# Attention B: value product and output projection moved from split float32r operands to plain fp32 matmuls, with the thread start times retuned

A Trainium2 kernel in raw Bass, reviewed for correctness before it was run.

## The reference

~~~python
import numpy as np
import jax
import jax.numpy as jnp
def _softmax(x, axis=-1):
    return jax.nn.softmax(x, axis=axis)
def _gelu(x):
    return jax.nn.gelu(x, approximate=True)
def _silu(x):
    return jax.nn.silu(x)
def _sigmoid(x):
    return jax.nn.sigmoid(x)
def _layernorm(x, axis=-1, eps=1e-05):
    m = jnp.mean(x, axis=axis, keepdims=True)
    v = jnp.var(x, axis=axis, keepdims=True)
    return (x - m) / jnp.sqrt(v + eps)
def _scatter_add(tgt, idx, src, axis=0):
    return tgt.at[idx].add(src)
def _segment_sum(src, seg, n):
    return jax.ops.segment_sum(src, seg, n)
kernel_name = 'mk_hybrid_d1_jaxref_r8_ac2b22'
def setup_inputs(seed: int=0):
    np.random.seed(seed)
    _w = jnp.asarray
    def _L0_attn_a_setup():
        import jax, jax.numpy as jnp
        import numpy as np
        DIM = 128
        DIM_HEADS = 128
        HEADS = 8
        DHEAD = DIM_HEADS // HEADS
        EPS = 1e-06
        def _l2norm(t, axis=-1):
            n = jnp.sqrt(jnp.sum(t * t, axis=axis, keepdims=True))
            return t / jnp.maximum(n, 1e-12)
        key = jax.random.key(seed)
        k1, k2, k3 = jax.random.split(key, 3)
        x = jax.random.normal(k1, (8, 512, DIM), dtype=jnp.float32)
        norm_weight = jnp.ones((DIM,), dtype=jnp.float32)
        w_qkv = jax.random.normal(k2, (3 * DIM_HEADS, DIM), dtype=jnp.float32) * (1.0 / np.sqrt(DIM))
        temperature = jnp.zeros((HEADS, 1, 1), dtype=jnp.float32)
        w_out = jax.random.normal(k3, (DIM, DIM_HEADS), dtype=jnp.float32) * (1.0 / np.sqrt(DIM_HEADS))
        return {'x': x, 'norm_weight': norm_weight, 'w_qkv': w_qkv, 'temperature': temperature, 'w_out': w_out}
    _L0_attn_a_in = _L0_attn_a_setup()
    def _L0_attn_b_setup():
        import jax, jax.numpy as jnp
        import numpy as np
        SPS_AMPLIFY = 1.5
        SPS_DAMPEN = 0.3
        SPS_DEEP_QUESTION = 0.1
        SPS_EXCLAIM = 0.85
        SPS_QUESTION = 0.25
        SPS_SUPER_EXCLAIM = 0.95
        B, S, D = (4, 256, 128)
        NUM_HEADS = 16
        HEAD_DIM = D // NUM_HEADS
        SCALE = HEAD_DIM ** (-0.5)
        def sps_pro(x):
            xn = jax.nn.sigmoid(x)
            mult = jnp.where(xn > SPS_SUPER_EXCLAIM, 2.0, jnp.where(xn > SPS_EXCLAIM, SPS_AMPLIFY, jnp.where(xn < SPS_DEEP_QUESTION, 0.1, jnp.where(xn < SPS_QUESTION, SPS_DAMPEN, 1.0))))
            return x * mult
        key = jax.random.key(seed)
        k0, k1, k2, k3, k4 = jax.random.split(key, 5)
        s = 1.0 / np.sqrt(D)
        return {'x': jax.random.normal(k0, (B, S, D), dtype=jnp.float32), 'W_qkv': jax.random.uniform(k1, (D, 3 * D), dtype=jnp.float32, minval=-s, maxval=s), 'b_qkv': jax.random.uniform(k2, (3 * D,), dtype=jnp.float32, minval=-s, maxval=s), 'W_proj': jax.random.uniform(k3, (D, D), dtype=jnp.float32, minval=-s, maxval=s), 'b_proj': jax.random.uniform(k4, (D,), dtype=jnp.float32, minval=-s, maxval=s)}
    _L0_attn_b_in = _L0_attn_b_setup()
    def _L0_ffn_setup():
        import jax, jax.numpy as jnp
        import numpy as np
        B, S, H, E, I, MAX_K, A_HID = (2, 256, 128, 8, 336, 6, 50)
        key = jax.random.key(seed)
        ks = jax.random.split(key, 10)
        sc = 0.02
        return {'hidden_states': jax.random.normal(ks[0], (B, S, H), dtype=jnp.float32), 'router_w': jax.random.normal(ks[1], (E, H), dtype=jnp.float32) * sc, 'actor_w1': jax.random.normal(ks[2], (A_HID, H), dtype=jnp.float32) * sc, 'actor_b1': jnp.zeros((A_HID,), dtype=jnp.float32), 'actor_w2': jax.random.normal(ks[3], (MAX_K, A_HID), dtype=jnp.float32) * sc, 'actor_b2': jnp.zeros((MAX_K,), dtype=jnp.float32), 'gate_w': jax.random.normal(ks[4], (E, I, H), dtype=jnp.float32) * sc, 'up_w': jax.random.normal(ks[5], (E, I, H), dtype=jnp.float32) * sc, 'down_w': jax.random.normal(ks[6], (E, H, I), dtype=jnp.float32) * sc}
    _L0_ffn_in = _L0_ffn_setup()
    _d = {'L0_attn_a_x': _L0_attn_a_in['x'], 'L0_attn_a_norm_weight': _L0_attn_a_in['norm_weight'], 'L0_attn_a_w_qkv': _L0_attn_a_in['w_qkv'], 'L0_attn_a_temperature': _L0_attn_a_in['temperature'], 'L0_attn_a_w_out': _L0_attn_a_in['w_out'], 'L0_attn_b_W_qkv': _L0_attn_b_in['W_qkv'], 'L0_attn_b_b_qkv': _L0_attn_b_in['b_qkv'], 'L0_attn_b_W_proj': _L0_attn_b_in['W_proj'], 'L0_attn_b_b_proj': _L0_attn_b_in['b_proj'], 'L0_ffn_router_w': _L0_ffn_in['router_w'], 'L0_ffn_actor_w1': _L0_ffn_in['actor_w1'], 'L0_ffn_actor_b1': _L0_ffn_in['actor_b1'], 'L0_ffn_actor_w2': _L0_ffn_in['actor_w2'], 'L0_ffn_actor_b2': _L0_ffn_in['actor_b2'], 'L0_ffn_gate_w': _L0_ffn_in['gate_w'], 'L0_ffn_up_w': _L0_ffn_in['up_w'], 'L0_ffn_down_w': _L0_ffn_in['down_w']}
    _x0 = _d['L0_attn_a_x']
    _d['L0_attn_a_x'] = jax.random.normal(jax.random.fold_in(jax.random.key(seed), 1), (4, 512, 128), dtype=_x0.dtype)
    del _x0
    return _d
def reference(L0_attn_a_x, L0_attn_a_norm_weight, L0_attn_a_w_qkv, L0_attn_a_temperature, L0_attn_a_w_out, L0_attn_b_W_qkv, L0_attn_b_b_qkv, L0_attn_b_W_proj, L0_attn_b_b_proj, L0_ffn_router_w, L0_ffn_actor_w1, L0_ffn_actor_b1, L0_ffn_actor_w2, L0_ffn_actor_b2, L0_ffn_gate_w, L0_ffn_up_w, L0_ffn_down_w):
    def _L0_attn_a_ref(x, norm_weight, w_qkv, temperature, w_out):
        import jax, jax.numpy as jnp
        import numpy as np
        DIM = 128
        DIM_HEADS = 128
        HEADS = 8
        DHEAD = DIM_HEADS // HEADS
        EPS = 1e-06
        def _l2norm(t, axis=-1):
            n = jnp.sqrt(jnp.sum(t * t, axis=axis, keepdims=True))
            return t / jnp.maximum(n, 1e-12)
        b, n, _ = x.shape
        ms = jnp.mean(x * x, axis=-1, keepdims=True)
        xn = x * jax.lax.rsqrt(ms + EPS) * norm_weight
        qkv = jnp.einsum('bnc,oc->bno', xn, w_qkv)
        qkv = qkv.reshape(b, n, 3, HEADS, DHEAD).transpose(2, 0, 3, 4, 1)
        q, k, v = (qkv[0], qkv[1], qkv[2])
        q = _l2norm(q)
        k = _l2norm(k)
        q = q * jnp.exp(temperature)
        sim = jnp.einsum('bhin,bhjn->bhij', q, k)
        attn = jax.nn.softmax(sim, axis=-1)
        out = jnp.einsum('bhij,bhjn->bhin', attn, v)
        out = out.transpose(0, 3, 1, 2).reshape(b, n, HEADS * DHEAD)
        return jnp.einsum('bnc,oc->bno', out, w_out)
    def _L0_attn_b_ref(x, W_qkv, b_qkv, W_proj, b_proj):
        import jax, jax.numpy as jnp
        import numpy as np
        SPS_AMPLIFY = 1.5
        SPS_DAMPEN = 0.3
        SPS_DEEP_QUESTION = 0.1
        SPS_EXCLAIM = 0.85
        SPS_QUESTION = 0.25
        SPS_SUPER_EXCLAIM = 0.95
        B, S, D = (4, 256, 128)
        NUM_HEADS = 16
        HEAD_DIM = D // NUM_HEADS
        SCALE = HEAD_DIM ** (-0.5)
        def sps_pro(x):
            xn = jax.nn.sigmoid(x)
            mult = jnp.where(xn > SPS_SUPER_EXCLAIM, 2.0, jnp.where(xn > SPS_EXCLAIM, SPS_AMPLIFY, jnp.where(xn < SPS_DEEP_QUESTION, 0.1, jnp.where(xn < SPS_QUESTION, SPS_DAMPEN, 1.0))))
            return x * mult
        qkv = jnp.einsum('bsd,de->bse', x, W_qkv) + b_qkv
        q, k, v = jnp.split(qkv, 3, axis=-1)
        attn = jnp.einsum('bsd,btd->bst', q, k) * SCALE
        attn = sps_pro(attn)
        attn = jax.nn.softmax(attn, axis=-1)
        out = jnp.einsum('bst,btd->bsd', attn, v)
        out = jnp.einsum('bsd,de->bse', out, W_proj) + b_proj
        return out
    def _L0_ffn_ref(hidden_states, router_w, actor_w1, actor_b1, actor_w2, actor_b2, gate_w, up_w, down_w):
        import jax, jax.numpy as jnp
        import numpy as np
        B, S, H, E, I, MAX_K, A_HID = (2, 256, 128, 8, 336, 6, 50)
        probs = jax.nn.softmax(jnp.einsum('bsh,eh->bse', hidden_states, router_w).astype(jnp.float32), axis=-1)
        a_h = jax.nn.gelu(jnp.einsum('bsh,ah->bsa', hidden_states, actor_w1) + actor_b1)
        actor_logits = jnp.clip(jnp.einsum('bsa,ka->bsk', a_h, actor_w2) + actor_b2, -30.0, 30.0)
        sampled_k = jnp.argmax(actor_logits, axis=-1) + 1
        order = jnp.argsort(-probs, axis=-1)
        rank = jnp.argsort(order, axis=-1)
        mask = rank < sampled_k[..., None]
        scores = jnp.where(mask, probs, 0.0).astype(hidden_states.dtype)
        out = jnp.zeros_like(hidden_states)
        for e in range(E):
            g = jnp.einsum('bsh,ih->bsi', hidden_states, gate_w[e])
            u = jnp.einsum('bsh,ih->bsi', hidden_states, up_w[e])
            y = jnp.einsum('bsi,hi->bsh', jax.nn.silu(g) * u, down_w[e])
            out = out + scores[..., e:e + 1] * y
        return out
    x = L0_attn_a_x
    x = x + _L0_attn_a_ref(_layernorm(x, axis=-1), L0_attn_a_norm_weight, L0_attn_a_w_qkv, L0_attn_a_temperature, L0_attn_a_w_out)
    x = x + _L0_ffn_ref(_layernorm(x, axis=-1), L0_ffn_router_w, L0_ffn_actor_w1, L0_ffn_actor_b1, L0_ffn_actor_w2, L0_ffn_actor_b2, L0_ffn_gate_w, L0_ffn_up_w, L0_ffn_down_w)
    x = x + _L0_attn_b_ref(_layernorm(x, axis=-1), L0_attn_b_W_qkv, L0_attn_b_b_qkv, L0_attn_b_W_proj, L0_attn_b_b_proj)
    x = x + _L0_ffn_ref(_layernorm(x, axis=-1), L0_ffn_router_w, L0_ffn_actor_w1, L0_ffn_actor_b1, L0_ffn_actor_w2, L0_ffn_actor_b2, L0_ffn_gate_w, L0_ffn_up_w, L0_ffn_down_w)
    return x
_drawn_inputs = setup_inputs
def setup_inputs(seed=0):
    import zlib
    import numpy as np
    out = dict(_drawn_inputs(seed))
    spreads = {'L0_attn_a_norm_weight': (1.0, 0.2),
     'L0_attn_a_temperature': (0.0, 0.8),
     'L0_ffn_actor_b1': (0.0, 0.8),
     'L0_ffn_actor_b2': (0.0, 0.8)}
    factors = {'L0_ffn_router_w': 8.0,
     'L0_ffn_actor_w1': 8.0,
     'L0_ffn_actor_w2': 8.0,
     'L0_ffn_gate_w': 8.0,
     'L0_ffn_up_w': 8.0,
     'L0_ffn_down_w': 8.0}
    for name, (base, spread) in spreads.items():
        noise = np.random.default_rng([zlib.crc32(name.encode()), seed]).standard_normal(out[name].shape)
        drawn = base * np.exp(spread * noise) if base else spread * noise
        out[name] = jnp.asarray(drawn.astype(out[name].dtype))
    for name, factor in factors.items():
        out[name] = (out[name] * factor).astype(out[name].dtype)
    return out
~~~

## The kernel before

This version passed the check below.

Parts that the change does not touch are left out, as marked.

~~~python
from contextlib import ExitStack
import concourse.bass as bass
from concourse import mybir
F32 = mybir.dt.float32
F32R = mybir.dt.float32r
BF16 = mybir.dt.bfloat16
ALU = mybir.AluOpType
ACT = mybir.ActivationFunctionType
AX_X = mybir.AxisListType.X
P = 128
NB = 4
T = 512
NT = T // P
D = 128
H, DH = 8, 16
E, I, CH = 8, 336, 21
KMAX, AH = 6, 50
LN_EPS, RMS_EPS = 1e-5, 1e-6
B_SCALE = 8 ** -0.5 / 10
X10, X25, X85, X95 = (-2.1972245773362196, -1.0986122886681098, 1.7346010553881064, 2.9444389791664403)
HL_LAG = 2
LAG = 4
NSL, NT2 = 2, 4
WCH = 3
WCOLS = WCH * P
NSTAGE = 6
NEG = -1e30
C_QKV, C_OUT, C_BQKV, C_BPROJ, C_ROUTER, C_ACTOR = 0, 384, 512, 896, 1024, 1032
C_ALL = C_ACTOR + P
A_STEPS = [(0, "stats"), (1, "xn"), (3, "xT"), (5, "aqk", 0), (6, "aqk", 1), (8, "av"), (9, "asim"), (10, "ass"),
           (11, "ascale"), (13, "asT"), (14, "amax"), (15, "aexp"), (17, "aT"), (19, "aav"), (21, "y")]
BEXP_AT = ((19, 0), (19, 1), (27, 2), (27, 3))
B_STEPS = ([(0, "stats"), (1, "xn"), (3, "xT"), (4, "xl"), (6, "bqk", 0), (7, "bqk", 1), (7, "bqkl", 0), (8, "bqkl", 1)]
           + [(10 + 4 * i, "bs", i) for i in range(NT)]
           + [(11 + 4 * i + part, "bsp", i, part) for i in range(NT) for part in range(4)]
           + [(15, "bv"), (17, "bvl"), *[(at, "bexp", i) for at, i in BEXP_AT]]
           + [(30 + j, "bpl", j) for j in range(NT)] + [(29 + j, "bpT", j) for j in range(NT)]
           + [(32, "bo", 0), (34, "bo", 1), (35, "bol"), (37, "by"), (38, "byx")])
B_EVERY = 21
A_STARTS = (-42, -30, 0, 18)
F_STEPS = [(0, "stats"), (1, "xn"), (3, "xT"), (4, "xl"), (6, "route"), (7, "rexp"), (7, "inner", 0), (8, "inner", 1),
           (9, "rsum"), (10, "rrank"), (10, "tanh"), (11, "gelu"), (13, "act"), (14, "actk"), (16, "sbc")]
GU_AFTER = {("tanh", 0): 0, ("act", 0): 1}
SHIFTS = 1
F_AHEAD = 21
TURNS = dict(xT=1, aqk=1, av=1, asim=1, asT=1, aT=1, aav=1, y=1, route=2, act=1, sbc=1, yT=1,
             bqk=1, bv=1, bs=1, bpT=1, bo=1, by=1)
FREED_BY = dict(asim="ascale", asT="amax", act="actk", bpT="bpl", bo="bol", by="byx")
COST = dict(stats=(0, 0, 1.2), xn=(0, 0, 1.1), xT=(.4, .5, 0), xl=(0, 0, .6), aqk=(.9, 1, 0), av=(.9, .5, 0),
            asim=(1.3, 0, 0), ass=(0, 0, .1), ascale=(0, 0, .3), asT=(.1, 0, 0), amax=(0, 0, .5), aexp=(0, 3, 0),
            aT=(.1, .2, .1), aav=(.9, .5, 0), y=(.9, 0, .6), route=(2, 1.1, .3), rexp=(0, 2.7, 0),
            rsum=(0, 0, 1.3), rrank=(0, 0, 1.1), tanh=(0, .5, 0), gelu=(0, 0, .6), act=(.9, 0, 0), actk=(0, 0, 1.3),
            sbc=(.4, .5, 0), yT=(.4, 0, .6), bqk=(.7, 1, 0), bqkl=(0, 0, 0), bs=(.7, .5, 0), bsp=(0, 0, .9),
            bv=(.7, 0, .6), bvl=(0, 0, .3), bexp=(0, 1.2, 0), bpT=(.4, .5, 0), bpl=(0, 0, .6), bo=(1.3, .3, 0),
            bol=(0, 0, .6), by=(.7, 0, 0), byx=(0, 0, 1.4))
DEBT = 1.0
def thread(kind, b, steps, start):
    norm = ("stats", "xn", "xT", "xl")
    return [start, [(s[0], (s[1], kind, b) if s[1] in norm else (s[1], b) + s[2:])
                    for s in sorted(steps, key=lambda v: v[0])], 0]
def needs(s):
    kind, b = s[0], s[-1] if s[0] in ("stats", "xn", "xT", "xl") else s[1]
    prev = b - 1
    if kind == "stats":
        return {"A": [], "F": [("y", b) if b < NB else ("byx", b - NB)], "B": [("yT", b)]}[s[1]]
    if kind == "xT" and s[1] == "A":
        return [("av", prev)]
    if kind in ("xT", "xl") and s[1] == "B":
        return [("bv", prev)]
    if kind == "yT":
        return [("down", CH * (b + 1) - 1)]
    return {"aqk": [("asim", prev)], "av": [("aav", prev)], "aexp": [("aT", prev)], "ascale": [("asT", prev), ("amax", prev)],
            "ass": [("ascale", prev)], "aT": [("aav", prev)], "aav": [("y", prev)], "amax": [("aexp", prev)],
            "bqk": [("bs", prev, NT - 1)], "bs": [("bpT", prev, NT - 1)], "bvl": [("bo", prev, 1)],
            "bv": [("bvl", prev)], "bpT": [("bo", prev, 1)], "bexp": [("byx", prev), ("bsp", b, s[-1], 3)], "bo": [("by", prev)],
            "route": [("act", prev)], "rsum": [("actk", prev)], "actk": [("sbc", prev)]}.get(kind, [])
def plan():
    last = CH * 2 * NB
    threads = [thread("F", n, F_STEPS, CH * n - F_AHEAD) for n in range(2 * NB)]
    threads += [[CH * (n + 1) + 3, [(0, ("yT", n))], 0] for n in range(2 * NB - 1)]
    threads += [thread("B", b, B_STEPS, CH + 3 + B_EVERY * b) for b in range(NB)]
    threads += [thread("A", b, A_STEPS, A_STARTS[b]) for b in range(NB)]
    pieces = [("wp", j) for j in range(3 * CH // WCH)]
    steps, done, order = [], set(), {}
    free_after = []
    debt = [0.0, 0.0]
    def ready(s):
        if not all(v in done or v[1] == -1 for v in needs(s)):
            return False
        if s[0] == "xn" and order[s[1:]] >= 2:
            two_before = [v for v, i in order.items() if i == order[s[1:]] - 2][0]
            if ("xT",) + two_before not in done:
# ... lines 93 to 99 left out
    def add(s):
        steps.append(s)
        done.add(s)
        if s[0] == "stats":
            order[s[1:]] = len(order)
        if s[0] in TURNS and not (s[0] == "bo" and s[2]):
            by = s
            if s[0] == "xT" and s[1] != "A":
                by = ("xl",) + s[1:]
            if s[0] in FREED_BY:
                by = (FREED_BY[s[0]],) + (s[1:2] if s[0] == "bo" else s[1:])
            free_after.extend([by] * TURNS[s[0]])
    k = A_STARTS[0] - 1
    while k < last - 1:
        if k + 1 < 0 or (k + 1) % CH or ("sbc", (k + 1) // CH) in done:
            k += 1
        else:
            for th in threads:
                th[0] -= th[0] <= k
        if k >= 0 and ("um", k) not in done:
            if k >= 2:
                add(("gu", k))
# ... lines 122 to 152 left out
def build(nc, x_d, small_d, gate_d, up_d, down_d, w2_d, cols_d, rows_d, out_d):
# ... lines 154 to 165 left out
    with ExitStack() as ctx:
# ... lines 167 to 176 left out
        X = sb("X", [P, NB * NT, D])
# ... lines 178 to 211 left out
        YT = sb("YT", [P, T])
# ... lines 213 to 222 left out
        ss, rs = (sb(n, [P, 2]) for n in ("ss", "rs"))
        simT, sim, attn, attnT = (sb(n, [P, P]) for n in ("simT", "sim", "attn", "attnT"))
        qn, amx, ars, ari = (sb(n, [P, 1]) for n in ("qn", "amx", "ars", "ari"))
        mark = cursor[0]
        stage = [sb(f"stage{i}", [P, WCOLS]) for i in range(NSTAGE)]
        end = cursor[0]
        cursor[0] = mark
        qF, kF = (sb(n, [P, T]) for n in ("qF", "kF"))
        qh, ql, kh, kl = (sb(n, [P, T], F32R) for n in ("qh", "ql", "kh", "kl"))
        vF = sb("vF", [P, NT, D])
        vh, vl = (sb(n, [P, NT, D], F32R) for n in ("vh", "vl"))
        Sb = sb("Sb", [P, NT, T])
        mk = [sb(f"mk{i}", [P, T], BF16) for i in range(4)]
        PTh, PTl = (sb(n, [P, NT, T], F32R) for n in ("PTh", "PTl"))
        oTh, oTl = (sb(n, [P, T], F32R) for n in ("oTh", "oTl"))
        bmx = sb("bmx", [P, NT])
        brs = sb("brs", [P, NT])
        bri = sb("bri", [P, NT])
        bt = sb("bt", [P, NT, D])
        cursor[0] = max(end, cursor[0])
        assert cursor[0] <= nc.sbuf_usable_end, cursor[0] - nc.sbuf_usable_end
        bank = [ctx.enter_context(nc.psum_tensor(f"bank{i}", [P, 512], F32)) for i in range(8)]
        OACC = bank[7]
        def sem(name):
            return ctx.enter_context(nc.semaphore(name))
# ... lines 248 to 258 left out
        wh_ready, wl_dve, wl_pool = sem("wh_ready"), sem("wl_dve"), sem("wl_pool")
        stats_ready, rstd_ready, xn_ready, xh_ready = (sem(n) for n in ("stats_ready", "rstd_ready", "xn_ready", "xh_ready"))
        m_full = [sem(f"m_full{i}") for i in range(3)]
        m_free = [sem(f"m_free{i}") for i in range(3)]
        sums_ready, norms_ready, simT_ready, simx_ready, aexp_done, ari_ready = (
            sem(n) for n in ("sums_ready", "norms_ready", "simT_ready", "simx_ready", "aexp_done", "ari_ready"))
        exp8_ready, factor_ready, inner_ready, th_ready, g_ready, sx_ready = (
            sem(n) for n in ("exp8_ready", "factor_ready", "inner_ready", "th_ready", "g_ready", "sx_ready"))
        pr_ready, chosen_ready = sem("pr_ready"), sem("chosen_ready")
        vh_ready = sem("vh_ready")
        pe_sub = sem("pe_sub")
        g_full, silu_done, u_full, t2_done, a_done = (sem(n) for n in ("g_full", "silu_done", "u_full", "t2_done", "a_done"))
        ahi_done, alo_done, down_done, y_free = (sem(n) for n in ("ahi_done", "alo_done", "down_done", "y_free"))
        qf_ready, qh_ready, qkl_ready, v_ready = (sem(n) for n in ("qf_ready", "qh_ready", "qkl_ready", "v_ready"))
        sp_ready, bexp_done = sem("sp_ready"), sem("bexp_done")
        pth_ready, oth_ready = sem("pth_ready"), sem("oth_ready")
        mk_ready = sem("mk_ready")
        stored = sem("stored")
        def m_bank(t):
            return bank[4 + t % 3]
        def wait_full(eng, t):
            eng.wait_ge(m_full[t % 3], t // 3 + 1)
        def wait_free(eng, t):
            eng.wait_ge(m_free[t % 3], t // 3 + 1)
        def n_free(t):
            return m_free[t % 3]
        def piece_of(j):
# ... lines 286 to 290 left out
        def _(sp):
            xv = x_d.rearrange("b (i p) c -> p b i c", p=P)
            sp.dma_start(X[:, 0:NT, :], xv[:, 0]).then_inc(x_loaded[0], 16)
            sp.dma_start(raw[:, :], small_d).then_inc(small_loaded, 16)
            sp.dma_start(cols[:, :], cols_d).then_inc(small_loaded, 16)
            sp.dma_start(X[:, NT:2 * NT, :], xv[:, 1]).then_inc(x_loaded[1], 16)
            sp.dma_start(rows[:, :], rows_d.partition_broadcast(P)).then_inc(rows_loaded, 16)
            sp.dma_start(w2[:, 0:KMAX], w2_d).then_inc(small_loaded, 16)
            for s in steps:
                if s[0] == "wp":
                    j = s[1]
                    if j >= NSTAGE:
                        i = j - NSTAGE
                        sp.wait_ge(wl_pool if i % 3 == 2 else wl_dve, i // 3 + 1 if i % 3 == 2 else i // 3 * 2 + i % 3 + 1)
                    at = j // 3 * WCOLS
                    sp.dma_start(stage[j % NSTAGE][:, :], (gate_d, up_d, down_d)[j % 3][:, at:at + WCOLS])\
# ... lines 307 to 310 left out
            for b in range(NB):
                wait_free(sp, turn_of["yT", NB + b])
                sp.dma_start(out_d.rearrange("b (i p) c -> p b i c", p=P)[:, b], X[:, NT * b:NT * b + NT, :])\
                  .then_inc(stored, 16)
            sp.wait_ge(stored, 16 * NB)
        @block.gpsimd
        def _(pool):
# ... lines 318 to 336 left out
            for s in steps:
# ... lines 338 to 352 left out
                if kind == "ass":
                    b = s[1]
                    pool.wait_ge(sums_ready, b + 1)
                    if b:
                        wait_free(pool, turn_of["asT", b - 1])
                    pool.tensor_tensor(rs[:, :], ss[:, :], nhalf[:, 0:2], ALU.pow).then_inc(norms_ready, 1)
                if kind == "bqkl":
                    _, b, j = s
                    wait_free(pool, turn_of["bqk", b, j])
                    full, hi, lo = ((qF, qh, ql), (kF, kh, kl))[j]
                    pool.tensor_tensor(lo[:, :], full[:, :], hi[:, :].bitcast(F32), ALU.subtract).then_inc(qkl_ready, 1)
                if kind == "bvl":
                    b = s[1]
                    pool.wait_ge(vh_ready, b + 1)
                    pool.tensor_tensor(vl[:, :, :], vF[:, :, :], vh[:, :, :].bitcast(F32), ALU.subtract).then_inc(v_ready, 1)
                if kind == "actk":
                    n = s[1]
                    pool.wait_ge(chosen_ready, n + 1)
                    if n:
                        wait_full(pool, turn_of["sbc", n - 1])
                    pool.tensor_tensor(sx[:, :, :, :], rk[:, :, :].unsqueeze(3).to_broadcast([P, NT, E, P // E]),
                                       pr[:, :, :].unsqueeze(3).to_broadcast([P, NT, E, P // E]), ALU.mult).then_inc(sx_ready, 1)
                if kind == "wp" and s[1] % 3 == 2:
                    j = s[1]
                    pool.wait_ge(wh_ready, j + 1)
                    hi, lo = piece_of(j)
                    pool.tensor_tensor(lo, stage[j % NSTAGE][:, :], hi.bitcast(F32), ALU.subtract).then_inc(wl_pool, 1)
                if kind == "inner" and s[2] == 0:
                    wait_free(pool, turn_of["route", s[1]] + 1)
# ... lines 382 to 391 left out
        def _(act):
            act.wait_ge(small_loaded, 48)
            act.activation(etemp[:, :], cols[:, 5:6], ACT.Exp).then_inc(etemp_ready, 1)
            act.activation(SWh[:, :], raw[:, C_BQKV:C_ALL], ACT.Copy).then_inc(swh_ready, 1)
            act.activation(bq[:, :], cols[:, 1:2], ACT.Copy, scale=B_SCALE).then_inc(bq_ready, 1)
            for s in steps:
                kind = s[0]
                if kind == "xT":
# ... lines 400 to 402 left out
                    if what == "A":
                        if b:
                            wait_full(act, turn_of["av", b - 1])
                        act.activation(xaT[:, :], m_bank(t)[:, :], ACT.Copy).then_inc(n_free(t), 1)
                        continue
                    if what == "F" and b >= 2:
                        act.wait_ge(u_full, CH * (b - 1))
                    if what == "B" and b:
                        wait_full(act, turn_of["bv", b - 1])
                    dst = xhF[b % 2] if what == "F" else xhS
                    act.activation(dst[:, :], m_bank(t)[:, :], ACT.Copy).then_inc(xh_ready, 1)
                if kind == "aqk":
                    _, b, j = s
                    t = turn_of[s]
                    if b:
                        wait_full(act, turn_of["asim", b - 1])
                    wait_full(act, t)
                    tiles = m_bank(t)[:, :].rearrange("p (i r c) -> p i r c", i=2, r=2)
                    act.activation(sq[:, 2 * j:2 * j + 2, :, :], tiles, ACT.Square)
                    act.activation(qk[:, 2 * j:2 * j + 2, :, :], tiles, ACT.Copy).then_inc(n_free(t), 1)
                if kind == "av":
                    b = s[1]
                    t = turn_of[s]
                    wait_full(act, t)
                    if b:
                        wait_full(act, turn_of["aav", b - 1])
                    act.activation(vT[:, :], m_bank(t)[:, :], ACT.Copy).then_inc(n_free(t), 1)
                if kind == "aexp":
                    b = s[1]
# ... lines 432 to 436 left out
                if kind == "aT":
                    b = s[1]
                    t = turn_of[s]
                    wait_full(act, t)
                    act.activation(attnT[:, :], m_bank(t)[:, 0:P], ACT.Copy).then_inc(n_free(t), 1)
                if kind == "aav":
                    b = s[1]
# ... lines 444 to 447 left out
                    act.wait_ge(ari_ready, b + 1)
                    act.activation(oA[:, :], m_bank(t)[:, :], ACT.Copy, scale=ari[:, 0:1]).then_inc(n_free(t), 1)
                if kind == "wp":
                    j = s[1]
                    act.wait_ge(stage_loaded[j % NSTAGE], 16 * (j // NSTAGE + 1))
                    hi, _lo = piece_of(j)
                    act.activation(hi, stage[j % NSTAGE][:, :], ACT.Copy).then_inc(wh_ready, 1)
                if kind == "rexp":
                    act.wait_ge(pe_sub, s[1] + 1)
                    act.activation(pe_[:, :, :], pe_[:, :, :], ACT.Exp).then_inc(exp8_ready, 1)
                if kind == "route":
# ... lines 459 to 464 left out
                    act.activation(hq[:, :], m_bank(t + 1)[0:AH, :], ACT.Square, bias=cols[0:AH, 4:5])\
                       .then_inc(n_free(t + 1), 1)
                if kind == "tanh":
                    n = s[1]
                    act.wait_ge(inner_ready, n + 1)
                    act.activation(hq[:, :], hq[:, :], ACT.Tanh, scale=0.7978845608028654).then_inc(th_ready, 1)
                if kind == "sbc":
# ... lines 472 to 474 left out
                    if n >= 2:
                        act.wait_ge(t2_done, CH * (n - 1))
                    act.activation(sbc[n % 2][:, :], m_bank(t)[:, :], ACT.Copy).then_inc(n_free(t), 1)
                if kind == "gu":
                    k = s[1]
# ... lines 480 to 483 left out
                if kind == "hl":
                    k = s[1]
                    act.wait_ge(a_done, k + 1)
                    if k >= 2:
                        act.wait_ge(down_done, k - 1)
                    act.activation(ah[k % 2][:, :], t2[k % NT2][:, :], ACT.Copy).then_inc(ahi_done, 1)
                if kind == "down" and s[1] % CH == CH - 1:
                    n = s[1] // CH
                    act.wait_ge(down_done, CH * (n + 1))
                    if n:
                        wait_full(act, turn_of["yT", n - 1])
                    act.activation(YT[:, :], OACC[:, :], ACT.Copy).then_inc(y_free, 1)
                if kind == "bqk":
                    _, b, j = s
# ... lines 498 to 500 left out
                    if b:
                        wait_full(act, turn_of["bs", b - 1, NT - 1])
                        act.wait_ge(qkl_ready, 2 * b)
                    wait_full(act, t)
                    full, hi = ((qF, qh), (kF, kh))[j]
                    if j == 0:
                        act.activation(full[:, :], m_bank(t)[:, :], ACT.Identity, bias=bq[:, 0:1], scale=B_SCALE)\
                           .then_inc(qf_ready, 1)
                    else:
                        act.activation(full[:, :], m_bank(t)[:, :], ACT.Identity, bias=cols[:, 2:3]).then_inc(qf_ready, 1)
                    act.wait_ge(qf_ready, 2 * b + j + 1)
                    act.activation(hi[:, :], full[:, :], ACT.Copy).then_inc(n_free(t), 1)
                if kind == "bs":
                    _, b, i = s
                    t = turn_of[s]
                    wait_full(act, t)
                    if b:
                        wait_full(act, turn_of["bpT", b - 1, NT - 1])
                    act.activation(Sb[:, i, :], m_bank(t)[:, :], ACT.Copy).then_inc(n_free(t), 1)
                if kind == "bexp":
                    _, b, i = s
                    act.wait_ge(sp_ready, NT * b + i + 1)
                    act.activation(Sb[:, i, :], Sb[:, i, :], ACT.Exp, bias=bmx[:, i:i + 1],
                                   accum_out=brs[:, i:i + 1]).then_inc(bexp_done, 1)
                if kind == "bpT":
                    _, b, j = s
                    t = turn_of[s]
                    wait_full(act, t)
                    if b:
                        wait_full(act, turn_of["bo", b - 1, 0])
                    act.activation(PTh[:, j, :], m_bank(t)[:, :], ACT.Copy).then_inc(pth_ready, 1)
                if kind == "bo" and s[2] == 1:
                    b = s[1]
                    t = turn_of["bo", b, 0]
                    wait_full(act, t)
                    if b:
                        wait_full(act, turn_of["by", b - 1])
                    act.activation(oTh[:, :], m_bank(t)[:, :], ACT.Copy).then_inc(oth_ready, 1)
        @block.vector
        def _(dve):
            did = [0]
            def chain(ins):
                did[0] += 1
                ins.then_inc(dve_did, 1)
                dve.wait_ge(dve_did, did[0])
            for e in range(E):
                if e:
# ... lines 548 to 552 left out
            for s in steps:
# ... lines 554 to 572 left out
                if kind == "xn":
# ... lines 574 to 584 left out
                    if seq == 0:
                        dve.wait_ge(small_loaded, 48)
                        dve.tensor_scalar(raw[:, 0:384], raw[:, 0:384], cols[:, 0:1], None, ALU.mult).then_inc(wn_ready, 1)
                        dve.wait_ge(wn_ready, 1)
                        dve.wait_ge(swh_ready, 1)
                        dve.tensor_tensor(SWl[:, :], raw[:, C_BQKV:C_ALL], SWh[:, :].bitcast(F32), ALU.subtract)\
                           .then_inc(swl_ready, 1)
                if kind == "xl":
# ... lines 593 to 596 left out
                    if what == "B" and b:
                        wait_full(dve, turn_of["bv", b - 1])
                    dve.tensor_tensor(dst[:, :], m_bank(t)[:, :], hi[:, :].bitcast(F32), ALU.subtract).then_inc(n_free(t), 1)
                if kind == "wp" and s[1] % 3 != 2:
                    j = s[1]
                    dve.wait_ge(wh_ready, j + 1)
                    hi, lo = piece_of(j)
                    dve.tensor_tensor(lo, stage[j % NSTAGE][:, :], hi.bitcast(F32), ALU.subtract).then_inc(wl_dve, 1)
                if kind == "ass":
                    b = s[1]
                    t = turn_of["asim", b]
                    wait_full(dve, t)
                    if b:
                        dve.wait_ge(norms_ready, b)
                    dve.tensor_scalar(ss[:, :], m_bank(t)[:, P:P + 2], 1e-24, None, ALU.max).then_inc(sums_ready, 1)
                if kind == "ascale":
                    b = s[1]
# ... lines 614 to 617 left out
                    dve.tensor_tensor(qn[:, :], rs[:, 1:2], etemp[:, 0:1], ALU.mult)
                    dve.tensor_scalar(simT[:, :], m_bank(t)[:, 0:P], rs[:, 0:1], None, ALU.mult).then_inc(n_free(t), 1)
                if kind == "amax":
                    b = s[1]
# ... lines 622 to 627 left out
                    dve.scalar_tensor_tensor(sim[:, :], m_bank(t)[:, 0:P], qn[:, 0:1], hmask[:, :], ALU.mult, ALU.add)\
                       .then_inc(n_free(t), 1)
                    wait_free(dve, t)
                    dve.tensor_reduce(amx[:, 0:1], sim[:, :], AX_X, ALU.max, negate=True).then_inc(simx_ready, 1)
                if kind == "aT":
                    b = s[1]
                    dve.wait_ge(aexp_done, b + 1)
                    if b:
                        wait_free(dve, turn_of["aav", b - 1])
                    dve.reciprocal(ari[:, :], ars[:, :]).then_inc(ari_ready, 1)
                if kind in ("y", "yT"):
                    t = turn_of[s]
                    q = s[1] % NB
                    wait_full(dve, t)
                    xs = X[:, NT * q:NT * q + NT, :].rearrange("p i d -> p (i d)")
                    dve.tensor_tensor(xs, m_bank(t)[:, :], xs, ALU.add).then_inc(n_free(t), 1)
                if kind == "route":
                    n = s[1]
# ... lines 646 to 649 left out
                    dve.tensor_tensor(pe_[:, :, :], lg, p4[:, 0].unsqueeze(2).to_broadcast([P, NT, E]),
                                      ALU.subtract).then_inc(pe_sub, 1)
                    dve.wait_ge(pe_sub, n + 1)
                    dve.tensor_copy(p4[:, 5], p4[:, 0]).then_inc(n_free(t), 1)
                if kind == "rsum":
                    n = s[1]
# ... lines 656 to 676 left out
                if kind == "actk":
# ... lines 678 to 683 left out
                    dve.scalar_tensor_tensor(al_[:, :, :], lg, 0.5,
                                             rows[:, 256:262].unsqueeze(1).to_broadcast([P, NT, KMAX]),
                                             ALU.mult, ALU.add).then_inc(n_free(t), 1)
                    wait_free(dve, t)
                    chain(dve.tensor_scalar(al_[:, :, :], al_[:, :, :], 30.0, -30.0, ALU.min, ALU.max))
# ... lines 689 to 695 left out
                if kind == "um":
                    k = s[1]
                    if k % CH == 0:
                        wait_free(dve, turn_of["sbc", k // CH])
                    dve.wait_ge(u_full, k + 1)
                    if k >= NT2:
# ... lines 702 to 704 left out
                if kind == "hl":
                    k = s[1]
                    dve.wait_ge(ahi_done, k + 1)
                    if k >= 2:
                        dve.wait_ge(down_done, k - 1)
                    dve.tensor_tensor(alo[k % 2][:, :], t2[k % NT2][:, :], ah[k % 2][:, :].bitcast(F32),
                                      ALU.subtract).then_inc(alo_done, 1)
                if kind == "bv":
                    b = s[1]
                    t = turn_of[s]
                    if b:
                        dve.wait_ge(v_ready, b)
                    wait_full(dve, t)
                    dve.tensor_tensor(vF[:, :, :], m_bank(t)[:, :].rearrange("p (i d) -> p i d", d=D),
                                      rows[:, 0:P].unsqueeze(1).to_broadcast([P, NT, D]), ALU.add).then_inc(n_free(t), 1)
                if kind == "bvl":
                    b = s[1]
                    wait_free(dve, turn_of["bv", b])
                    if b:
                        wait_full(dve, turn_of["bo", b - 1, 0])
                    dve.tensor_copy(vh[:, :, :], vF[:, :, :]).then_inc(vh_ready, 1)
                if kind == "bsp":
                    _, b, i, part = s
                    x_ = Sb[:, i, :]
                    step_no = 3 * (NT * b + i)
                    if part == 0:
                        wait_free(dve, turn_of["bs", b, i])
                        dve.tensor_scalar(mk[0][:, :], x_, X10 / 10, 2.0, ALU.is_ge, ALU.mult)
                        chain(dve.tensor_scalar(mk[1][:, :], x_, X25 / 10, 7.0, ALU.is_ge, ALU.mult))
                        dve.tensor_tensor(mk[0][:, :], mk[0][:, :], mk[1][:, :], ALU.add).then_inc(mk_ready, 1)
                    if part == 1:
                        dve.tensor_scalar(mk[2][:, :], x_, X85 / 10, 5.0, ALU.is_gt, ALU.mult)
                        chain(dve.tensor_scalar(mk[3][:, :], x_, X95 / 10, 5.0, ALU.is_gt, ALU.mult))
                        dve.tensor_tensor(mk[2][:, :], mk[2][:, :], mk[3][:, :], ALU.add).then_inc(mk_ready, 1)
                    if part == 2:
                        dve.wait_ge(mk_ready, step_no + 2)
                        chain(dve.tensor_tensor(mk[0][:, :], mk[0][:, :], mk[2][:, :], ALU.add))
                        dve.scalar_tensor_tensor(x_, mk[0][:, :], 1.0, x_, ALU.add, ALU.mult).then_inc(mk_ready, 1)
                    if part == 3:
                        dve.wait_ge(mk_ready, step_no + 3)
                        dve.tensor_reduce(bmx[:, i:i + 1], x_, AX_X, ALU.max, negate=True).then_inc(sp_ready, 1)
                if kind == "bpl":
                    _, b, j = s
                    t = turn_of["bpT", b, j]
                    dve.wait_ge(pth_ready, NT * b + j + 1)
                    if b:
                        wait_full(dve, turn_of["bo", b - 1, 0])
                    dve.tensor_tensor(PTl[:, j, :], m_bank(t)[:, :], PTh[:, j, :].bitcast(F32), ALU.subtract).then_inc(n_free(t), 1)
                    if j == 0:
                        dve.reciprocal(bri[:, :], brs[:, :])
                if kind == "bol":
                    b = s[1]
                    t = turn_of["bo", b, 0]
                    dve.wait_ge(oth_ready, b + 1)
                    dve.tensor_tensor(oTl[:, :], m_bank(t)[:, :], oTh[:, :].bitcast(F32), ALU.subtract).then_inc(n_free(t), 1)
                if kind == "byx":
                    b = s[1]
                    t = turn_of["by", b]
                    wait_full(dve, t)
                    for i in range(NT):
                        r = dve.scalar_tensor_tensor(bt[:, i, :], m_bank(t)[:, i * P:i * P + P], bri[:, i:i + 1],
                                                     rows[:, P:2 * P], ALU.mult, ALU.add)
                    chain(r)
                    xs = X[:, NT * b:NT * b + NT, :]
                    dve.tensor_tensor(xs, xs, bt[:, :, :], ALU.add).then_inc(n_free(t), 1)
        @block.tensor
        def _(pe):
            def turn(t):
                if t >= 3:
                    wait_free(pe, t - 3)
                return m_bank(t)
            def three(out, lh, ll, rh, rl, start=True, stop=True):
                pe.matmul(out, lh, rh, start=start, stop=False)
                pe.matmul(out, lh, rl, start=False, stop=False)
                return pe.matmul(out, ll, rh, start=False, stop=stop)
            def swide(c, n):
                return SWh[:, c - C_BQKV:c - C_BQKV + n], SWl[:, c - C_BQKV:c - C_BQKV + n]
            pe.wait_ge(consts_ready, 1)
            for s in steps:
# ... lines 784 to 822 left out
                if kind == "asT":
                    b = s[1]
                    t = turn_of[s]
                    wait_free(pe, turn_of["asim", b])
                    pe.transpose(turn(t)[:, 0:P], simT[:, :], ident[:, :]).then_inc(m_full[t % 3], 1)
                if kind == "aT":
# ... lines 829 to 832 left out
                if kind == "aav":
                    b = s[1]
                    t = turn_of[s]
                    wait_free(pe, turn_of["aT", b])
                    pe.matmul(turn(t)[:, :], attnT[:, :], vT[:, :], start=True, stop=True).then_inc(m_full[t % 3], 1)
                if kind == "y":
                    b = s[1]
# ... lines 840 to 846 left out
                if kind == "route":
# ... lines 848 to 860 left out
                    wh, wl = swide(C_ACTOR, P)
                    three(m[:, :], wh, wl, xh[:, :], xl[:, :]).then_inc(m_full[(t + 1) % 3], 1)
                if kind == "act":
                    n = s[1]
# ... lines 865 to 878 left out
                if kind == "gu":
# ... lines 880 to 886 left out
                    if k >= 2:
                        pe.wait_ge(silu_done, k - 1)
                    three(bank[k % 2][:, :], WGh[:, c, :], WGl[:, c, :], xh, xl).then_inc(g_full, 1)
                    if k >= 2:
                        pe.wait_ge(t2_done, k - 1)
                    three(bank[2 + k % 2][:, :], WUh[:, c, :], WUl[:, c, :], xh, xl).then_inc(u_full, 1)
                if kind == "down":
                    k = s[1]
# ... lines 895 to 900 left out
                    three(OACC[:, :], WDh[:, c, :], WDl[:, c, :], ah[k % 2][:, :], alo[k % 2][:, :],
                          start=(c == 0), stop=(c == CH - 1)).then_inc(down_done, 1)
                if kind == "yT":
                    n = s[1]
# ... lines 905 to 910 left out
                if kind == "bqk":
# ... lines 912 to 914 left out
                    wh, wl = swide(C_BQKV + P * j, P)
                    three(turn(t)[:, :], wh, wl, xhS[:, :], xlS[:, :]).then_inc(m_full[t % 3], 1)
                if kind == "bv":
                    b = s[1]
# ... lines 919 to 925 left out
                if kind == "bs":
                    _, b, i = s
                    t = turn_of[s]
                    pe.wait_ge(qkl_ready, 2 * b + 2)
                    a = slice(i * P, i * P + P)
                    three(turn(t)[:, :], qh[:, a], ql[:, a], kh[:, :], kl[:, :]).then_inc(m_full[t % 3], 1)
                if kind == "bpT":
                    _, b, j = s
                    t = turn_of[s]
                    pe.wait_ge(bexp_done, NT * (b + 1))
                    m = turn(t)
                    for i in range(NT):
                        r = pe.transpose(m[:, i * P:i * P + P], Sb[:, i, j * P:j * P + P], ident[:, :])
                    r.then_inc(m_full[t % 3], 1)
                if kind == "bo":
                    _, b, half = s
                    t = turn_of["bo", b, 0]
                    if half == 0:
                        pe.wait_ge(v_ready, b + 1)
                    m = turn(t)
                    for j in (2 * half, 2 * half + 1):
                        wait_free(pe, turn_of["bpT", b, j])
                        r = three(m[:, :], vh[:, j, :], vl[:, j, :], PTh[:, j, :], PTl[:, j, :],
                                  start=(j == 0), stop=(j == NT - 1))
                    if half == 1:
                        r.then_inc(m_full[t % 3], 1)
                if kind == "by":
                    b = s[1]
                    t = turn_of[s]
                    wait_free(pe, turn_of["bo", b, 0])
                    m = turn(t)
                    wh, wl = swide(C_BPROJ, P)
                    for i in range(NT):
                        a = slice(i * P, i * P + P)
                        r = three(m[:, a], oTh[:, a], oTl[:, a], wh, wl)
                    r.then_inc(m_full[t % 3], 1)
def kernel(L0_attn_a_x, L0_attn_a_norm_weight, L0_attn_a_w_qkv, L0_attn_a_temperature, L0_attn_a_w_out,
           L0_attn_b_W_qkv, L0_attn_b_b_qkv, L0_attn_b_W_proj, L0_attn_b_b_proj, L0_ffn_router_w,
           L0_ffn_actor_w1, L0_ffn_actor_b1, L0_ffn_actor_w2, L0_ffn_actor_b2, L0_ffn_gate_w, L0_ffn_up_w,
           L0_ffn_down_w):
    import numpy as np
    import concourse.bacc as bacc
    from concourse.bass_utils import run_bass_kernel_spmd
    a = lambda v: np.asarray(v)
# ... lines 970 to 998 left out
    args = [nc.dram_tensor(f"in_{n}", v.shape, F32, kind="ExternalInput").ap() for n, v in arrays.items()]
    args.append(nc.dram_tensor("out", arrays["x"].shape, F32, kind="ExternalOutput").ap())
# ... lines 1001 to 1004 left out
~~~

## The change

The change drops the high/low float32r split for P·V and for the output projection of the second attention, and feeds `v`, `PT`, `oT` and the raw projection weights to the tensor engine as fp32. That removes the steps `bvl`, `bpl` and `bol` with their buffers and semaphores, so the transposed probabilities and the attention output each need one ScalarE copy. `bo` becomes four steps, one per key block, interleaved with the `bpT` transposes. The planner's needs, bank-release table, costs and start times are updated to match.

~~~diff
--- before.py
+++ after.py
@@ -32,28 +32,28 @@
 BEXP_AT = ((19, 0), (19, 1), (27, 2), (27, 3))
 B_STEPS = ([(0, "stats"), (1, "xn"), (3, "xT"), (4, "xl"), (6, "bqk", 0), (7, "bqk", 1), (7, "bqkl", 0), (8, "bqkl", 1)]
            + [(10 + 4 * i, "bs", i) for i in range(NT)]
            + [(11 + 4 * i + part, "bsp", i, part) for i in range(NT) for part in range(4)]
-           + [(15, "bv"), (17, "bvl"), *[(at, "bexp", i) for at, i in BEXP_AT]]
-           + [(30 + j, "bpl", j) for j in range(NT)] + [(29 + j, "bpT", j) for j in range(NT)]
-           + [(32, "bo", 0), (34, "bo", 1), (35, "bol"), (37, "by"), (38, "byx")])
-B_EVERY = 21
-A_STARTS = (-42, -30, 0, 18)
+           + [(15, "bv"), *[(at, "bexp", i) for at, i in BEXP_AT]]
+           + [(29 + j, "bpT", j) for j in range(NT)] + [(31 + j, "bo", j) for j in range(NT)]
+           + [(36, "by"), (37, "byx")])
+A_STARTS = (-42, -24, 0, 18)
+B_STARTS = (24, 45, 66, 87)
 F_STEPS = [(0, "stats"), (1, "xn"), (3, "xT"), (4, "xl"), (6, "route"), (7, "rexp"), (7, "inner", 0), (8, "inner", 1),
            (9, "rsum"), (10, "rrank"), (10, "tanh"), (11, "gelu"), (13, "act"), (14, "actk"), (16, "sbc")]
 GU_AFTER = {("tanh", 0): 0, ("act", 0): 1}
 SHIFTS = 1
 F_AHEAD = 21
 TURNS = dict(xT=1, aqk=1, av=1, asim=1, asT=1, aT=1, aav=1, y=1, route=2, act=1, sbc=1, yT=1,
              bqk=1, bv=1, bs=1, bpT=1, bo=1, by=1)
-FREED_BY = dict(asim="ascale", asT="amax", act="actk", bpT="bpl", bo="bol", by="byx")
+FREED_BY = dict(asim="ascale", asT="amax", act="actk", by="byx")
 COST = dict(stats=(0, 0, 1.2), xn=(0, 0, 1.1), xT=(.4, .5, 0), xl=(0, 0, .6), aqk=(.9, 1, 0), av=(.9, .5, 0),
             asim=(1.3, 0, 0), ass=(0, 0, .1), ascale=(0, 0, .3), asT=(.1, 0, 0), amax=(0, 0, .5), aexp=(0, 3, 0),
             aT=(.1, .2, .1), aav=(.9, .5, 0), y=(.9, 0, .6), route=(2, 1.1, .3), rexp=(0, 2.7, 0),
             rsum=(0, 0, 1.3), rrank=(0, 0, 1.1), tanh=(0, .5, 0), gelu=(0, 0, .6), act=(.9, 0, 0), actk=(0, 0, 1.3),
             sbc=(.4, .5, 0), yT=(.4, 0, .6), bqk=(.7, 1, 0), bqkl=(0, 0, 0), bs=(.7, .5, 0), bsp=(0, 0, .9),
-            bv=(.7, 0, .6), bvl=(0, 0, .3), bexp=(0, 1.2, 0), bpT=(.4, .5, 0), bpl=(0, 0, .6), bo=(1.3, .3, 0),
-            bol=(0, 0, .6), by=(.7, 0, 0), byx=(0, 0, 1.4))
+            bv=(.7, 0, .6), bexp=(0, 1.2, 0), bpT=(.4, .5, 0), bo=(.9, .1, 0),
+            by=(.9, 0, 0), byx=(0, 0, 1.4))
 DEBT = 1.0
 def thread(kind, b, steps, start):
     norm = ("stats", "xn", "xT", "xl")
     return [start, [(s[0], (s[1], kind, b) if s[1] in norm else (s[1], b) + s[2:])
@@ -70,16 +70,15 @@
     if kind == "yT":
         return [("down", CH * (b + 1) - 1)]
     return {"aqk": [("asim", prev)], "av": [("aav", prev)], "aexp": [("aT", prev)], "ascale": [("asT", prev), ("amax", prev)],
             "ass": [("ascale", prev)], "aT": [("aav", prev)], "aav": [("y", prev)], "amax": [("aexp", prev)],
-            "bqk": [("bs", prev, NT - 1)], "bs": [("bpT", prev, NT - 1)], "bvl": [("bo", prev, 1)],
-            "bv": [("bvl", prev)], "bpT": [("bo", prev, 1)], "bexp": [("byx", prev), ("bsp", b, s[-1], 3)], "bo": [("by", prev)],
+            "bqk": [("bs", prev, NT - 1)], "bs": [("bpT", prev, NT - 1)], "bv": [("bo", prev, NT - 1)], "bpT": [("bo", prev, NT - 1)] + [("bexp", b, i) for i in range(NT)], "bexp": [("byx", prev), ("bsp", b, s[-1], 3)], "bo": [("by", prev)],
             "route": [("act", prev)], "rsum": [("actk", prev)], "actk": [("sbc", prev)]}.get(kind, [])
 def plan():
     last = CH * 2 * NB
     threads = [thread("F", n, F_STEPS, CH * n - F_AHEAD) for n in range(2 * NB)]
     threads += [[CH * (n + 1) + 3, [(0, ("yT", n))], 0] for n in range(2 * NB - 1)]
-    threads += [thread("B", b, B_STEPS, CH + 3 + B_EVERY * b) for b in range(NB)]
+    threads += [thread("B", b, B_STEPS, B_STARTS[b]) for b in range(NB)]
     threads += [thread("A", b, A_STEPS, A_STARTS[b]) for b in range(NB)]
     pieces = [("wp", j) for j in range(3 * CH // WCH)]
     steps, done, order = [], set(), {}
     free_after = []
@@ -106,9 +105,11 @@
             by = s
             if s[0] == "xT" and s[1] != "A":
                 by = ("xl",) + s[1:]
             if s[0] in FREED_BY:
-                by = (FREED_BY[s[0]],) + (s[1:2] if s[0] == "bo" else s[1:])
+                by = (FREED_BY[s[0]],) + s[1:]
+            if s[0] == "bo":
+                by = ("bo", s[1], NT - 1)
             free_after.extend([by] * TURNS[s[0]])
     k = A_STARTS[0] - 1
     while k < last - 1:
         if k + 1 < 0 or (k + 1) % CH or ("sbc", (k + 1) // CH) in done:
@@ -228,14 +229,13 @@
         end = cursor[0]
         cursor[0] = mark
         qF, kF = (sb(n, [P, T]) for n in ("qF", "kF"))
         qh, ql, kh, kl = (sb(n, [P, T], F32R) for n in ("qh", "ql", "kh", "kl"))
-        vF = sb("vF", [P, NT, D])
-        vh, vl = (sb(n, [P, NT, D], F32R) for n in ("vh", "vl"))
+        v = sb("v", [P, NT, D])
         Sb = sb("Sb", [P, NT, T])
         mk = [sb(f"mk{i}", [P, T], BF16) for i in range(4)]
-        PTh, PTl = (sb(n, [P, NT, T], F32R) for n in ("PTh", "PTl"))
-        oTh, oTl = (sb(n, [P, T], F32R) for n in ("oTh", "oTl"))
+        PT = sb("PT", [P, NT, T])
+        oT = sb("oT", [P, T])
         bmx = sb("bmx", [P, NT])
         brs = sb("brs", [P, NT])
         bri = sb("bri", [P, NT])
         bt = sb("bt", [P, NT, D])
@@ -264,15 +264,13 @@
             sem(n) for n in ("sums_ready", "norms_ready", "simT_ready", "simx_ready", "aexp_done", "ari_ready"))
         exp8_ready, factor_ready, inner_ready, th_ready, g_ready, sx_ready = (
             sem(n) for n in ("exp8_ready", "factor_ready", "inner_ready", "th_ready", "g_ready", "sx_ready"))
         pr_ready, chosen_ready = sem("pr_ready"), sem("chosen_ready")
-        vh_ready = sem("vh_ready")
         pe_sub = sem("pe_sub")
         g_full, silu_done, u_full, t2_done, a_done = (sem(n) for n in ("g_full", "silu_done", "u_full", "t2_done", "a_done"))
         ahi_done, alo_done, down_done, y_free = (sem(n) for n in ("ahi_done", "alo_done", "down_done", "y_free"))
-        qf_ready, qh_ready, qkl_ready, v_ready = (sem(n) for n in ("qf_ready", "qh_ready", "qkl_ready", "v_ready"))
+        qf_ready, qkl_ready = sem("qf_ready"), sem("qkl_ready")
         sp_ready, bexp_done = sem("sp_ready"), sem("bexp_done")
-        pth_ready, oth_ready = sem("pth_ready"), sem("oth_ready")
         mk_ready = sem("mk_ready")
         stored = sem("stored")
         def m_bank(t):
             return bank[4 + t % 3]
@@ -360,12 +358,8 @@
                     _, b, j = s
                     wait_free(pool, turn_of["bqk", b, j])
                     full, hi, lo = ((qF, qh, ql), (kF, kh, kl))[j]
                     pool.tensor_tensor(lo[:, :], full[:, :], hi[:, :].bitcast(F32), ALU.subtract).then_inc(qkl_ready, 1)
-                if kind == "bvl":
-                    b = s[1]
-                    pool.wait_ge(vh_ready, b + 1)
-                    pool.tensor_tensor(vl[:, :, :], vF[:, :, :], vh[:, :, :].bitcast(F32), ALU.subtract).then_inc(v_ready, 1)
                 if kind == "actk":
                     n = s[1]
                     pool.wait_ge(chosen_ready, n + 1)
                     if n:
@@ -527,16 +521,16 @@
                     t = turn_of[s]
                     wait_full(act, t)
                     if b:
                         wait_full(act, turn_of["bo", b - 1, 0])
-                    act.activation(PTh[:, j, :], m_bank(t)[:, :], ACT.Copy).then_inc(pth_ready, 1)
-                if kind == "bo" and s[2] == 1:
+                    act.activation(PT[:, j, :], m_bank(t)[:, :], ACT.Copy).then_inc(n_free(t), 1)
+                if kind == "bo" and s[2] == NT - 1:
                     b = s[1]
                     t = turn_of["bo", b, 0]
                     wait_full(act, t)
                     if b:
                         wait_full(act, turn_of["by", b - 1])
-                    act.activation(oTh[:, :], m_bank(t)[:, :], ACT.Copy).then_inc(oth_ready, 1)
+                    act.activation(oT[:, :], m_bank(t)[:, :], ACT.Copy).then_inc(n_free(t), 1)
         @block.vector
         def _(dve):
             did = [0]
             def chain(ins):
@@ -712,18 +706,12 @@
                 if kind == "bv":
                     b = s[1]
                     t = turn_of[s]
                     if b:
-                        dve.wait_ge(v_ready, b)
+                        wait_full(dve, turn_of["bo", b - 1, 0])
                     wait_full(dve, t)
-                    dve.tensor_tensor(vF[:, :, :], m_bank(t)[:, :].rearrange("p (i d) -> p i d", d=D),
+                    dve.tensor_tensor(v[:, :, :], m_bank(t)[:, :].rearrange("p (i d) -> p i d", d=D),
                                       rows[:, 0:P].unsqueeze(1).to_broadcast([P, NT, D]), ALU.add).then_inc(n_free(t), 1)
-                if kind == "bvl":
-                    b = s[1]
-                    wait_free(dve, turn_of["bv", b])
-                    if b:
-                        wait_full(dve, turn_of["bo", b - 1, 0])
-                    dve.tensor_copy(vh[:, :, :], vF[:, :, :]).then_inc(vh_ready, 1)
                 if kind == "bsp":
                     _, b, i, part = s
                     x_ = Sb[:, i, :]
                     step_no = 3 * (NT * b + i)
@@ -742,22 +730,11 @@
                         dve.scalar_tensor_tensor(x_, mk[0][:, :], 1.0, x_, ALU.add, ALU.mult).then_inc(mk_ready, 1)
                     if part == 3:
                         dve.wait_ge(mk_ready, step_no + 3)
                         dve.tensor_reduce(bmx[:, i:i + 1], x_, AX_X, ALU.max, negate=True).then_inc(sp_ready, 1)
-                if kind == "bpl":
-                    _, b, j = s
-                    t = turn_of["bpT", b, j]
-                    dve.wait_ge(pth_ready, NT * b + j + 1)
-                    if b:
-                        wait_full(dve, turn_of["bo", b - 1, 0])
-                    dve.tensor_tensor(PTl[:, j, :], m_bank(t)[:, :], PTh[:, j, :].bitcast(F32), ALU.subtract).then_inc(n_free(t), 1)
-                    if j == 0:
-                        dve.reciprocal(bri[:, :], brs[:, :])
-                if kind == "bol":
-                    b = s[1]
-                    t = turn_of["bo", b, 0]
-                    dve.wait_ge(oth_ready, b + 1)
-                    dve.tensor_tensor(oTl[:, :], m_bank(t)[:, :], oTh[:, :].bitcast(F32), ALU.subtract).then_inc(n_free(t), 1)
+                if kind == "bpT" and s[2] == 0:
+                    dve.wait_ge(bexp_done, NT * (s[1] + 1))
+                    dve.reciprocal(bri[:, :], brs[:, :])
                 if kind == "byx":
                     b = s[1]
                     t = turn_of["by", b]
                     wait_full(dve, t)
@@ -937,28 +914,25 @@
                     for i in range(NT):
                         r = pe.transpose(m[:, i * P:i * P + P], Sb[:, i, j * P:j * P + P], ident[:, :])
                     r.then_inc(m_full[t % 3], 1)
                 if kind == "bo":
-                    _, b, half = s
+                    _, b, j = s
                     t = turn_of["bo", b, 0]
-                    if half == 0:
-                        pe.wait_ge(v_ready, b + 1)
-                    m = turn(t)
-                    for j in (2 * half, 2 * half + 1):
-                        wait_free(pe, turn_of["bpT", b, j])
-                        r = three(m[:, :], vh[:, j, :], vl[:, j, :], PTh[:, j, :], PTl[:, j, :],
-                                  start=(j == 0), stop=(j == NT - 1))
-                    if half == 1:
+                    if j == 0:
+                        wait_free(pe, turn_of["bv", b])
+                    m = turn(t)
+                    wait_free(pe, turn_of["bpT", b, j])
+                    r = pe.matmul(m[:, :], v[:, j, :], PT[:, j, :], start=(j == 0), stop=(j == NT - 1))
+                    if j == NT - 1:
                         r.then_inc(m_full[t % 3], 1)
                 if kind == "by":
                     b = s[1]
                     t = turn_of[s]
                     wait_free(pe, turn_of["bo", b, 0])
                     m = turn(t)
-                    wh, wl = swide(C_BPROJ, P)
                     for i in range(NT):
                         a = slice(i * P, i * P + P)
-                        r = three(m[:, a], oTh[:, a], oTl[:, a], wh, wl)
+                        r = pe.matmul(m[:, a], oT[:, a], raw[:, C_BPROJ:C_BPROJ + P], start=True, stop=True)
                     r.then_inc(m_full[t % 3], 1)
 def kernel(L0_attn_a_x, L0_attn_a_norm_weight, L0_attn_a_w_qkv, L0_attn_a_temperature, L0_attn_a_w_out,
            L0_attn_b_W_qkv, L0_attn_b_b_qkv, L0_attn_b_W_proj, L0_attn_b_b_proj, L0_ffn_router_w,
            L0_ffn_actor_w1, L0_ffn_actor_b1, L0_ffn_actor_w2, L0_ffn_actor_b2, L0_ffn_gate_w, L0_ffn_up_w,
~~~

## The check

The check is the build for the chip, then a run in the instruction-level simulator with its race detector on. The run must end, and the outputs must be finite and agree with the reference within bounds. The ways it can end:

A. it passes
B. a data race: two accesses to the same memory (SBUF, PSUM or DRAM) that nothing orders, a PSUM bank conflict among them
C. a semaphore race: a wait that different increments can meet, or an increment or clear that is not ordered with a wait and can change what the wait sees
D. deadlock or hang: instructions wait on each other for ever, whether the build finds the cycle, the simulator stops, or the run times out
E. NaN or inf turns up in an output or on the way
F. wrong values: finite, but they differ from the reference by more than the check allows
G. a read of memory that was never written or still holds another tile's data, or an access out of bounds
H. the build refuses the kernel: no space, an operand or instruction that the hardware rules do not allow, or a check of the builder such as low-precision accumulation
I. the chip stops the program with an error

## The review, before the run

**Rotating PSUM banks.** Turn t uses `bank[4 + t % 3]`, and the PE waits for turn t-3 to be freed.
- `bpT` left `FREED_BY`, so the planner counts it free at its own step. ScalarE does release it there: `act.activation(PT[:, j, :], ...).then_inc(n_free(t), 1)`.
- `bo` takes one turn at j = 0. It is recorded as freed by `("bo", s[1], NT - 1)`, where ScalarE copies `oT` and increments `n_free`.
- Each turn still gets one full and one free increment. `m_full` rises only on the j = 3 matmul.

**`PT`.** ScalarE writes it after `wait_full(act, turn_of["bo", b - 1, 0])`, which covers all four earlier reads because the PE completes in order. The PE reads block j after `wait_free(pe, turn_of["bpT", b, j])`. Safe.

**`v`.** VectorE overwrites it only after the previous `bo` is full, and the PE waits for the free of `bv`. It starts 12288 bytes past `mark`. The aliased stages end at 6·384·4 = 9216, so there is no new overlap with weight staging.

**`oT`.** It is written after `by` of b-1 is full. It is read after `wait_free(pe, turn_of["bo", b, 0])`. Safe.

**`brs` and `bri`.** The reciprocal moved to `bpT` 0 behind `dve.wait_ge(bexp_done, NT * (s[1] + 1))`, so all four sums exist. The next `bexp` waits on `sp_ready`, raised by a later VectorE instruction, because `bs` of b+1 needs `bpT` 3 of b. The reciprocal carries no increment, and `bol`, which used to order it before `byx`, is gone. However, `byx` comes about eight chunks later. In between, VectorE's `u_full` waits depend on PE waits for `t2_done` from `um` instructions issued after the reciprocal, so the read is ordered.

**Deadlock.** Every new wait names an earlier planned step:
- `bv` and `bpT` need the previous `bo` 3.
- `bpT` needs all four `bexp`, so neither the PE nor VectorE can block ahead of them.
- `bo` needs the previous `by`.

**Least trusted place.** `bo` 0 (slot 31) now precedes `bpT` 3 (slot 32) while holding one of three banks until `bo` 3. If other threads took two turns between them, `bpT` 3 would need the bank that only `bo` 3 releases, and planning would stick.
- B starts at 24 + 21b, so `bo` 0 falls at phase 13 of a 21-slot chunk and `bpT` 3 at phase 14.
- The F thread takes `act` at 13 and `sbc` at 16. Its two-turn `route` is at 6 and `yT` is at 3.
- `bs` 0 of the next batch needs `bpT` 3, and the A threads should be done by then (nominally slot 39).
- At most one foreign turn fits nominally. If `act` is t, then `bpT` 2 is t+1, `bo` 0 is t+2, and `bpT` 3 is t+3, waiting only for `actk` at 14.
- `sbc` may slip one slot behind `bo` 3, still before the chunk boundary. Part of the planner is not shown, so a delay rule could disturb this.

**Accumulation.** `start=(j == 0)`, `stop=(j == NT - 1)` in a bank held throughout; other PE work between goes to other banks. In `by`, each 128-column slice is one complete matmul. The PSUM page of the Trainium skill says a first matmul clears bits and leaves data, so finished slices survive.

**Layout and numerics.** `raw[:, C_BPROJ:C_BPROJ + P]` is the source of the old split, and VectorE scales only columns 0:384. Both operands are fp32, as in the existing `aav`. Precision should not fall; a near-tie in the later expert ranking could flip. `byx` still normalises by `bri` and adds the bias.

**Leftovers.** No visible code uses the removed names. The start change moves only A's second batch, from -30 to -24, and keeps the order of the norms. `B_STARTS` equals the old formula.

Chances: A 0.79, B 0.05, C 0.02, D 0.06, E 0.01, F 0.03, G 0.01, H 0.02, I 0.01.

Forecast: A

## The result

The version passed the check.

## Why

The run ended and its outputs agreed with the reference. The lines below show why; the realised plan and the error margin are not printed.

**One increment for four matmuls.** Only the last `bo` matmul raises `m_full`: `if j == NT - 1: r.then_inc(m_full[t % 3], 1)`. Two waits ahead of overwrites rest on it. ScalarE refills `PT` after `wait_full(act, turn_of["bo", b - 1, 0])`, and VectorE refills `v` after the same wait on its own queue. The Trainium skill's page "TensorE: Matmul & The Clock Gate" says matmuls start and complete in program order, so the fourth completion covers all four reads. On the j = 0 matmul, the increment would have covered only the first of the four reads, and turn counts would still add up (not run).

**Operands in.** `wait_free(pe, turn_of["bv", b])` orders `v`, and `wait_free(pe, turn_of["bpT", b, j])` orders each `PT` block, because both increments now come from the instruction that writes the buffer. `oT` works the same way through `wait_free(pe, turn_of["bo", b, 0])`. That wait also orders the PE's direct read of `raw`: ScalarE, which raises it, began with `act.wait_ge(small_loaded, 48)`, the full count of three DMAs. VectorE rewrites `raw[:, 0:384]`; `by` reads columns 896 to 1023.

**`brs` and `bri`.** Formerly the reciprocal ran in `bpl` 0, behind its wait on `pth_ready`. That path is gone, and `dve.wait_ge(bexp_done, NT * (s[1] + 1))` replaces it. Without that line nothing local would order the reciprocal behind ScalarE's sums (not run). The wait is itself safe only because all four `bexp`, and the `bsp` steps they need, are planned before `bpT` 0; the list has `bexp` at 19 and 27 and `bpT` at 29, and `needs` now says so outright. With `bpT` 0 ahead of a `bsp` part 3, VectorE would wait for an exponential that waits for a later VectorE instruction.

The reciprocal has no increment of its own. Before `byx` reads `bri`, the nominal plan puts other VectorE work with self-waits, for instance the `chain` in `actk`: `bpT` 0 is at phase 11 of a chunk, `actk` at 14, `byx` at 19. Re-use of `bri` is closed by `chain(r)` in the previous `byx`, which waits until the last read has completed.

**The bank held across `bpT` 3.** In code order come `bpT` 2, `bo` 0, `bpT` 3, `bo` 1, `bo` 2, `bo` 3. `bo` 0 takes a turn t that ScalarE frees after `bo` 3. With two foreign turns between `bo` 0 and `bpT` 3, `bpT` 3 would get turn t+3 and need the free of t, which needs `bo` 3, which needs `bpT` 3. The nominal slots leave room: `act`, `bpT` 2 and `bo` 0 share a slot. If threads are walked in list order, which has F before B (that loop is not printed), `act` comes first, so `bpT` 3 takes the turn after `bo` 0 and its bank waits for the free that `actk` raises. The planner's table agrees with the code: `by = ("bo", s[1], NT - 1)`.

**Accumulation.** Start and stop fall on j = 0 and j = 3, and the bank stays with `bo` throughout. In `by` each 128-column slice is one complete matmul, so a later slice's start cannot spoil an unfinished sum.

**Not settled.** How close the bank schedule came to the two-turn case, and how far the values lie from the bound, are not shown. The pass shows only that both held.

## On a chip

The Trainium skill's page "VectorE: DVE Perf Modes" reports that a same-engine read of a just-written per-partition scalar can be stale on silicon without a semaphore; by the code's nominal slots `bri` has intervening VectorE work with self-waits before `byx`, but no chip run shows it. Timing, and the rounding of the new plain fp32 matmuls on silicon, rest on nothing shown.

## The review in hindsight

The forecast was right. The deciding step was the worked turn count in "Least trusted place": placing `act`, `bpT` 2, `bo` 0 and `bpT` 3 at t to t+3 showed that in the nominal slots `bpT` 3 waits for `actk` and not for the bank `bo` holds. The second was checking that each removed semaphore had a successor: the increment of the copying instruction for `PT` and `oT`, the free of `bv` for `v`, and `bexp_done` for `brs`.

Two arguments were thinner than they could be. For `bri` the review relied on `um` and `t2_done`, whose code is partly left out, where the printed `chain` in `actk` gives a direct VectorE self-wait at a nominal slot in between. And it checked the contents of `raw[:, C_BPROJ:C_BPROJ + P]` but did not say what orders the PE's new direct read behind the load; ScalarE's `act.wait_ge(small_loaded, 48)`, reached through the free of `bo`, does.

## What to carry to other kernels

When a change deletes a conversion step, list every ordering that step's waits and increments supplied, including ones for small side values such as a reciprocal, and find the line that supplies each one now. When one accumulation is split into steps that hold a bank, count the turns that can fall between its first step and any step it still needs; with three rotating banks, two foreign turns would have been too many. When an operand is newly read straight from a loaded buffer, trace the reader back to the full count of the load's semaphore.
